# Two-layer recurrent kernel: gates moved to direct sigmoid, cell and memory updates moved to interleaved scans, scale factors unified

A Trainium2 kernel in raw Bass, reviewed for correctness before it was run.

## The reference

~~~python
import numpy as np
import jax
import jax.numpy as jnp
def _softmax(x, axis=-1):
    return jax.nn.softmax(x, axis=axis)
def _gelu(x):
    return jax.nn.gelu(x, approximate=True)
def _silu(x):
    return jax.nn.silu(x)
def _sigmoid(x):
    return jax.nn.sigmoid(x)
def _layernorm(x, axis=-1, eps=1e-05):
    m = jnp.mean(x, axis=axis, keepdims=True)
    v = jnp.var(x, axis=axis, keepdims=True)
    return (x - m) / jnp.sqrt(v + eps)
def _scatter_add(tgt, idx, src, axis=0):
    return tgt.at[idx].add(src)
def _segment_sum(src, seg, n):
    return jax.ops.segment_sum(src, seg, n)
kernel_name = 'mk_cond_resid_d2_seqx_r4_062244'
def setup_inputs(seed: int=0):
    np.random.seed(seed)
    _w = jnp.asarray
    def _rec_inputs():
        import jax
        import jax.numpy as jnp
        _rk = jax.random.key(seed)
        x = -0.000125 + 0.9999 * jax.random.normal(jax.random.fold_in(_rk, 1), (8, 512, 256), jnp.float32)
        _lenS = 512 - jax.random.randint(jax.random.fold_in(_rk, 7), (8,), 0, max(1, 512 // 4) + 1, jnp.int32)
        _lenS2 = 512 - jax.random.randint(jax.random.fold_in(_rk, 8), (8,), 0, max(1, 512 // 4) + 1, jnp.int32)
        cond_1024 = -0.00493535 + 1.00056 * jax.random.normal(jax.random.fold_in(_rk, 11), (8, 256), jnp.float32)
        return (x, cond_1024)
    x, cond_1024 = _rec_inputs()
    def _L0_cond_setup():
        import jax, jax.numpy as jnp
        import numpy as np
        import math
        D = 256
        H = 256
        key = jax.random.key(seed)
        k1, k2, k3, k4 = jax.random.split(key, 4)
        x = jax.random.normal(k1, (64, 128, D), dtype=jnp.float32)
        h0 = jax.random.normal(k2, (64, H), dtype=jnp.float32)
        Wx = jax.random.normal(k3, (D, 4 * H), dtype=jnp.float32) / math.sqrt(D)
        Wh = jax.random.normal(k4, (H, 4 * H), dtype=jnp.float32) / math.sqrt(H)
        b = jnp.zeros((4 * H,), dtype=jnp.float32)
        return {'x': x, 'h0': h0, 'Wx': Wx, 'Wh': Wh, 'b': b}
    _L0_cond_all = _L0_cond_setup()
    _L0_cond_in = {k: v for k, v in _L0_cond_all.items() if k in ('Wx', 'Wh', 'b')}
    del _L0_cond_all
    def _L1_cond_setup():
        import jax, jax.numpy as jnp
        import numpy as np
        INPUT_DIM = 256
        LATENT_DIM = 256
        key = jax.random.key(seed)
        ks = jax.random.split(key, 8)
        B, T = (64, 128)
        concat_dim = INPUT_DIM + LATENT_DIM
        s = lambda fan_in: 1.0 / np.sqrt(fan_in)
        return {'x': jax.random.normal(ks[0], (B, T, INPUT_DIM), dtype=jnp.float32), 'h0': jax.random.normal(ks[1], (B, LATENT_DIM), dtype=jnp.float32), 'w_W': jax.random.uniform(ks[2], (concat_dim, 2 * LATENT_DIM), jnp.float32, -s(concat_dim), s(concat_dim)), 'w_b': jax.random.uniform(ks[3], (2 * LATENT_DIM,), jnp.float32, -s(concat_dim), s(concat_dim)), 'wx_W': jax.random.uniform(ks[4], (INPUT_DIM, LATENT_DIM), jnp.float32, -s(INPUT_DIM), s(INPUT_DIM)), 'wx_b': jax.random.uniform(ks[5], (LATENT_DIM,), jnp.float32, -s(INPUT_DIM), s(INPUT_DIM)), 'wh_W': jax.random.uniform(ks[6], (LATENT_DIM, LATENT_DIM), jnp.float32, -s(LATENT_DIM), s(LATENT_DIM)), 'wh_b': jax.random.uniform(ks[7], (LATENT_DIM,), jnp.float32, -s(LATENT_DIM), s(LATENT_DIM))}
    _L1_cond_all = _L1_cond_setup()
    _L1_cond_in = {k: v for k, v in _L1_cond_all.items() if k in ('w_W', 'w_b', 'wx_W', 'wx_b', 'wh_W', 'wh_b')}
    del _L1_cond_all
    return {'x': x, 'cond_1024': cond_1024, 'L0_cond_Wx': _L0_cond_in['Wx'], 'L0_cond_Wh': _L0_cond_in['Wh'], 'L0_cond_b': _L0_cond_in['b'], 'L1_cond_w_W': _L1_cond_in['w_W'], 'L1_cond_w_b': _L1_cond_in['w_b'], 'L1_cond_wx_W': _L1_cond_in['wx_W'], 'L1_cond_wx_b': _L1_cond_in['wx_b'], 'L1_cond_wh_W': _L1_cond_in['wh_W'], 'L1_cond_wh_b': _L1_cond_in['wh_b']}
def reference(x, cond_1024, L0_cond_Wx, L0_cond_Wh, L0_cond_b, L1_cond_w_W, L1_cond_w_b, L1_cond_wx_W, L1_cond_wx_b, L1_cond_wh_W, L1_cond_wh_b):
    import jax
    import jax.numpy as jnp
    def _L0_cond_ref(x, h0, Wx, Wh, b):
        import jax, jax.numpy as jnp
        import numpy as np
        import math
        D = 256
        H = 256
        Hdim = h0.shape[1]
        xW = jnp.einsum('ntd,dk->ntk', x, Wx) + b
        c0 = jnp.zeros_like(h0)
        def step(carry, xw_t):
            prev_h, prev_c = carry
            a = xw_t + prev_h @ Wh
            i = jax.nn.sigmoid(a[:, :Hdim])
            f = jax.nn.sigmoid(a[:, Hdim:2 * Hdim])
            o = jax.nn.sigmoid(a[:, 2 * Hdim:3 * Hdim])
            g = jnp.tanh(a[:, 3 * Hdim:])
            next_c = f * prev_c + i * g
            next_h = o * jnp.tanh(next_c)
            return ((next_h, next_c), next_h)
        xW_t = jnp.swapaxes(xW, 0, 1)
        _, hs = jax.lax.scan(step, (h0, c0), xW_t)
        hn = jnp.swapaxes(hs, 0, 1)
        return hn
    def _L1_cond_ref(x, h0, w_W, w_b, wx_W, wx_b, wh_W, wh_b):
        import jax, jax.numpy as jnp
        import numpy as np
        INPUT_DIM = 256
        LATENT_DIM = 256
        xT = jnp.swapaxes(x, 0, 1)
        def step(h, x_t):
            fused = jax.nn.sigmoid(jnp.concatenate([x_t, h], axis=-1) @ w_W + w_b)
            hidden_state, output_state = jnp.split(fused, 2, axis=-1)
            memory_state = x_t @ wx_W + wx_b + hidden_state * (h @ wh_W + wh_b)
            h_new = output_state * h + (1.0 - output_state) * jnp.tanh(memory_state)
            return (h_new, h_new)
        _, hs = jax.lax.scan(step, h0, xT)
        return jnp.swapaxes(hs, 0, 1)
    x = x + _L0_cond_ref(x, cond_1024, L0_cond_Wx, L0_cond_Wh, L0_cond_b)
    x = x + _L1_cond_ref(x, cond_1024, L1_cond_w_W, L1_cond_w_b, L1_cond_wx_W, L1_cond_wx_b, L1_cond_wh_W, L1_cond_wh_b)
    return x
_drawn_inputs = setup_inputs
def setup_inputs(seed=0):
    import zlib
    import numpy as np
    out = dict(_drawn_inputs(seed))
    spreads = {'L0_cond_b': (0.0, 0.1)}
    factors = {'L1_cond_w_b': 8.0, 'L1_cond_wh_b': 3.902}
    for name, (base, spread) in spreads.items():
        noise = np.random.default_rng([zlib.crc32(name.encode()), seed]).standard_normal(out[name].shape)
        drawn = base * np.exp(spread * noise) if base else spread * noise
        out[name] = jnp.asarray(drawn.astype(out[name].dtype))
    for name, factor in factors.items():
        out[name] = (out[name] * factor).astype(out[name].dtype)
    return out
~~~

## The kernel before

This version passed the check below.

~~~python
import concourse.bass as bass
from concourse import mybir
from contextlib import ExitStack
def recurrent_layers(nc, x, state0, wx0, wh0, b0, wx1, wh1, b1, out):
    F32 = mybir.dt.float32
    F16 = mybir.dt.float16
    ALU = mybir.AluOpType
    ACT = mybir.ActivationFunctionType
    AX = mybir.AxisListType
    P = 128
    STEPS = 512
    B = 8
    K = 2
    S = K * B
    PART = 2
    SP = K * PART * B
    CH = 4
    CHUNK = CH * S
    BODY = 2 * CH
    LAG = BODY
    M0, M1 = 8, 6
    GI, F, O = [6, 7, 0, 1], [2, 3], [4, 5]
    HID, OUT, CAND, MEM = [0, 1], [2, 3], [4, 5], [4, 5]
    VS = 64.0
    WS = 64.0
    ACC = VS * WS
    ctx = ExitStack()
    with ctx:
        def sb(name, shape, dt=F32):
            return ctx.enter_context(nc.sbuf_tensor(name, shape, dt))
        def sem(name):
            return ctx.enter_context(nc.semaphore(name))
        xs = sb("xs", [P, STEPS * S])
        stage = sb("stage", [P, 2 * K * (M0 + M1) * P])
        WCOLS = {"wx0": M0 * P, "wh0": M0 * P, "wx1": M1 * P, "wh1": M1 * P}
        wparts = {n: sb(n + "_parts", [P, PART, K, c], F16) for n, c in WCOLS.items()}
        NB = M0 + 8
        bias = sb("bias", [P, NB])
        bias_hi = sb("bias_hi", [P, NB], F16)
        bias_lo = sb("bias_lo", [P, NB], F16)
        bias_mv = sb("bias_mv", [P, NB, CH, PART, B], F16)
        ones = sb("ones", [P, P])
        ident = sb("ident", [P, P], F16)
        cond = sb("cond", [P, S])
        x_parts = sb("x_parts", [P, 2, CH, K, PART, B], F16)
        x1_parts = sb("x1_parts", [P, 2, CH, K, PART, B], F16)
        h0_parts = sb("h0_parts", [P, K, PART, B], F16)
        h1_parts = sb("h1_parts", [P, K, PART, B], F16)
        h0_all = sb("h0_all", [P, BODY, S])
        h1_all = sb("h1_all", [P, BODY, S])
        h1_half = sb("h1_half", [P, S])
        z_gi = sb("z_gi", [P, 2 * S])
        z_f = sb("z_f", [P, S])
        z_o = sb("z_o", [P, S])
        gi = sb("gi", [P, 2 * S])
        t_f = sb("t_f", [P, S])
        t_o = sb("t_o", [P, S])
        o_gate = sb("o_gate", [P, S])
        added = sb("added", [P, S])
        kept = sb("kept", [P, S])
        cell = sb("cell", [P, S])
        t_cell = sb("t_cell", [P, S])
        z_hid = sb("z_hid", [P, S])
        z_cand = sb("z_cand", [P, S])
        z_out = sb("z_out", [P, S])
        t_hid = sb("t_hid", [P, S])
        t_out = sb("t_out", [P, S])
        gated = sb("gated", [P, S])
        mem = sb("mem", [P, S])
        keep = sb("keep", [P, S])
        fresh = sb("fresh", [P, S])
        t_mem = sb("t_mem", [P, S])
        new = sb("new", [P, S])
        xm = sb("xm", [P, 2, CH, S])
        def bank(name):
            return ctx.enter_context(nc.psum_tensor(name, [P, 512], F32))
        WIDTH = CH * PART * B
        b_gi = [bank(f"b_gi_out_mem{i}") for i in range(2)]
        b_f = [bank(f"b_f_cand{i}") for i in range(2)]
        b_o = [bank(f"b_o{i}") for i in range(2)]
        b_hid = [bank(f"b_hid{i}") for i in range(2)]
        def cols(banks, first, tiles):
            return [t[:, first * WIDTH:(first + tiles) * WIDTH]
                    .rearrange("p (t m q b) -> p t m q b", t=CH, m=tiles, q=PART) for t in banks]
        s_gi, s_out, s_mem = cols(b_gi, 0, 4), cols(b_gi, 4, 2), cols(b_gi, 6, 2)
        s_f, s_cand = cols(b_f, 0, 2), cols(b_f, 2, 2)
        s_o, s_hid = cols(b_o, 0, 2), cols(b_hid, 0, 2)
        dma_x0, dma_x, dma_small = sem("dma_x0"), sem("dma_x"), sem("dma_small")
        dma_w = {n: sem("dma_" + n) for n in WCOLS}
        out_stored = sem("out_stored")
        ident_set, ident_ready = sem("ident_set"), sem("ident_ready")
        hi_ready, lo_ready = sem("hi_ready"), sem("lo_ready")
        bias_split, bias_ready = sem("bias_split"), sem("bias_ready")
        state_hi, state_ready = sem("state_hi"), sem("state_ready")
        h0_ready, h0_whole = sem("h0_ready"), sem("h0_whole")
        gi_summed, f_summed, o_summed = sem("gi_summed"), sem("f_summed"), sem("o_summed")
        z_gi_ready, z_f_ready, z_o_ready = sem("z_gi_ready"), sem("z_f_ready"), sem("z_o_ready")
        gi_ready, f_ready, t_o_ready, cell_tanh = sem("gi_ready"), sem("f_ready"), sem("t_o_ready"), sem("cell_tanh")
        kept_ready, cell_ready = sem("kept_ready"), sem("cell_ready")
        h1_ready, h1_whole = sem("h1_ready"), sem("h1_whole")
        hid_summed, cand_summed, out_summed = sem("hid_summed"), sem("cand_summed"), sem("out_summed")
        z_hid_ready, z_cand_ready, z_out_ready = sem("z_hid_ready"), sem("z_cand_ready"), sem("z_out_ready")
        t_hid_ready, t_out_ready, mem_tanh = sem("t_hid_ready"), sem("t_out_ready"), sem("mem_tanh")
        gated_ready, mem_ready, new_ready = sem("gated_ready"), sem("mem_ready"), sem("new_ready")
        x_hi, x_split, x_used = sem("x_hi"), sem("x_split"), sem("x_used")
        x1_ready, x1_hi, x1_split, x1_used = sem("x1_ready"), sem("x1_hi"), sem("x1_split"), sem("x1_used")
        mem_summed, xm_ready, out_ready = sem("mem_summed"), sem("xm_ready"), sem("out_ready")
        STAGE_AT, at = {}, 0
        for n, c in WCOLS.items():
            STAGE_AT[n] = at
            at += K * c
        def staged(n):
            return stage[:, STAGE_AT[n]:STAGE_AT[n] + K * WCOLS[n]].rearrange("p (k c) -> p k c", k=K)
        SPLITS = [
            ("wx0", 0, 3 * K * P, WS / 2), ("wx0", 3 * K * P, 4 * K * P, WS),
            ("wh0", 0, 3 * K * P, WS / 4), ("wh0", 3 * K * P, 4 * K * P, WS / 2),
            ("wx1", 0, 2 * K * P, WS / 2), ("wx1", 2 * K * P, 3 * K * P, WS),
            ("wh1", 0, 3 * K * P, WS / 4),
        ]
        DONE = {n: 1 + max(i for i, s in enumerate(SPLITS) if s[0] == n) for n in WCOLS}
        FIRST = 16
        block = ctx.enter_context(nc.Block())
        LOOP_FROM, LOOP_TO = 2 * BODY, STEPS - BODY
        def slots(eng, slot):
            for t in range(LOOP_FROM):
                slot(0, 0, t)
            with eng.Fori(LOOP_FROM // BODY, LOOP_TO // BODY, 1) as turn:
                base, base_c = eng.snap(turn * BODY), eng.snap(turn * (BODY // CH))
                for t in range(BODY):
                    slot(base, base_c, t)
            for t in range(LOOP_TO, STEPS + LAG + 1):
                slot(0, 0, t)
        def when(base, t):
            return None if not isinstance(base, int) else t
        def chunk_of(c0, c):
            return xs[:, bass.ds(c0 * CHUNK + c * CHUNK, CHUNK)]
        def pair(t, par, q):
            return t[:, par].rearrange("p t k q b -> p q (t k) b")[:, q]
        @block.sync
        def _(sp):
            def rows(a, lo, hi):
                return a[:, lo:hi]
            sp.dma_start(staged("wx0"), wx0).then_inc(dma_w["wx0"], 16)
            sp.dma_start(xs[:, 0:FIRST * S], rows(x, 0, FIRST * S)).then_inc(dma_x0, 16)
            sp.dma_start(staged("wh0"), wh0).then_inc(dma_w["wh0"], 16)
            sp.dma_start(staged("wx1"), wx1).then_inc(dma_w["wx1"], 16)
            sp.dma_start(staged("wh1"), wh1).then_inc(dma_w["wh1"], 16)
            sp.dma_start(xs[:, FIRST * S:], rows(x, FIRST * S, STEPS * S)).then_inc(dma_x, 16)
            W = BODY * S
            with sp.Fori(0, STEPS // BODY, 1) as n:
                sp.wait_ge(out_ready, n * 2 + 2)
                sp.dma_start(out[:, bass.ds(n * W, W)], xs[:, bass.ds(n * W, W)]).then_inc(out_stored, 16)
            sp.wait_ge(out_stored, 16 * (STEPS // BODY))
        @block.gpsimd
        def _(pool):
            pool.dma_start(cond[:, :], state0).then_inc(dma_small, 16)
            pool.dma_start(bias[:, 0:M0], b0).then_inc(dma_small, 16)
            pool.dma_start(bias[:, M0:NB], b1).then_inc(dma_small, 16)
            pool.memset(ones[:, :], WS).then_inc(ident_set, 1)
            pool.wait_ge(ident_set, 1)
            pool.affine_select(out=ident[:, :], in_=ones[:, :], compare_op=ALU.is_equal, fill=0.0,
                               base=0, pattern=[[-1, P]], channel_multiplier=1).then_inc(ident_ready, 1)
        @block.scalar
        def _(act):
            def x_high(c, b4):
                act.activation(pair(x_parts, c % 2, 0), chunk_of(b4, c).rearrange("p (a b) -> p a b", b=B),
                               ACT.Copy, scale=VS).then_inc(x_hi, 1)
            act.wait_ge(dma_x0, 16)
            for c in range(2):
                x_high(c, 0)
            for n, lo, hi, f in SPLITS:
                act.wait_ge(dma_w[n], 16)
                act.activation(wparts[n][:, 0, :, lo:hi], staged(n)[:, :, lo:hi], ACT.Copy, scale=f).then_inc(hi_ready, 1)
            def tanh(out_, in_, scale, done):
                act.activation(out_[:, :], in_[:, :], ACT.Tanh, scale=scale).then_inc(done, 1)
            def slot(base, b4, t):
                n = when(base, t)
                u = t - LAG
                c, tt = t // CH, t % CH
                l0 = n is None or n < STEPS
                l1 = n is None or LAG <= n < STEPS + LAG
                if l0:
                    act.wait_ge(z_gi_ready, base + t + 1)
                    tanh(gi, z_gi, 1 / ACC, gi_ready)
                    act.wait_ge(z_f_ready, base + t + 1)
                    tanh(t_f, z_f, 1 / ACC, f_ready)
                    act.wait_ge(z_o_ready, base + t + 1)
                    tanh(t_o, z_o, 1 / ACC, t_o_ready)
                    act.wait_ge(t_o_ready, base + t + 1)
                    act.activation(o_gate[:, :], t_o[:, :], ACT.Copy, bias=VS, scale=VS)
                if l1:
                    act.wait_ge(z_hid_ready, base + u + 1)
                    tanh(t_hid, z_hid, 1 / ACC, t_hid_ready)
                if l0:
                    act.wait_ge(cell_ready, base + t + 1)
                    tanh(t_cell, cell, 0.5, cell_tanh)
                if l1:
                    if n is None or n > LAG:
                        act.wait_ge(h1_whole, base + u)
                        act.activation(h1_half[:, :], h1_all[:, (t - 1) % BODY, :], ACT.Copy, scale=0.5)
                    act.wait_ge(z_out_ready, base + u + 1)
                    tanh(t_out, z_out, 1 / ACC, t_out_ready)
                    act.wait_ge(t_out_ready, base + u + 1)
                    act.activation(fresh[:, :], t_out[:, :], ACT.Copy, bias=VS, scale=-VS)
                if l1:
                    act.wait_ge(mem_ready, base + u + 1)
                    tanh(t_mem, mem, 1 / ACC, mem_tanh)
                if tt == 1 and (n is None or c + 2 < STEPS // CH):
                    act.wait_ge(x_used, b4 + c + 1)
                    x_high(c + 2, b4)
                if tt == 0 and (n is None or 1 <= c <= STEPS // CH):
                    if n is None or c > 2:
                        act.wait_ge(x1_used, b4 + c - 2)
                    act.wait_ge(x1_ready, b4 + c)
                    act.activation(pair(x1_parts, (c - 1) % 2, 0), chunk_of(b4, c - 1).rearrange("p (a b) -> p a b", b=B),
                                   ACT.Copy, scale=VS).then_inc(x1_hi, 1)
            slots(act, slot)
        @block.vector
        def _(dve):
            V = nc.vector
            def parts(t, q):
                return t.rearrange("p k q b -> p q k b")[:, q]
            def add_parts(z, sums, done):
                V.tensor_reduce(z.rearrange("p (m b) -> p m b", b=B), sums.rearrange("p m q b -> p m b q"),
                                AX.X, ALU.add).then_inc(done, 1)
            def heads(t):
                return t.rearrange("p (k b) -> p k b", k=K)
            def steps_of(t, c):
                first = (c % 2) * CH
                return t[:, first:first + CH, :].rearrange("p t s -> p (t s)")
            def one_plus(o, t, by, done=None):
                ins = V.scalar_tensor_tensor(out=o[:, :], in0=t, scalar=1.0, in1=by, op0=ALU.add, op1=ALU.mult)
                if done is not None:
                    ins.then_inc(done, 1)
            dve.wait_ge(dma_small, 48)
            V.memset(cell[:, :], 0.0)
            c3 = cond[:, :].rearrange("p (k b) -> p k b", k=K)
            V.tensor_scalar_mul(parts(h0_parts, 0), c3, 2 * VS)
            V.tensor_scalar_mul(parts(h1_parts, 0), c3, 2 * VS)
            V.tensor_scalar_mul(h1_half[:, :], cond[:, :], VS).then_inc(state_hi, 1)
            for lo, hi, f in ((0, 6, WS / 2), (6, 8, WS), (8, 14, WS / 2), (14, 16, WS)):
                ins = V.tensor_scalar_mul(bias_hi[:, lo:hi], bias[:, lo:hi], f)
            ins.then_inc(bias_split, 1)
            dve.wait_ge(state_hi, 1)
            for h in (h0_parts, h1_parts):
                V.scalar_tensor_tensor(out=parts(h, 1), in0=c3, scalar=2 * VS, in1=parts(h, 0),
                                       op0=ALU.mult, op1=ALU.subtract).then_inc(state_ready, 1)
            dve.wait_ge(bias_split, 1)
            for lo, hi, f in ((0, 6, WS / 2), (6, 8, WS), (8, 14, WS / 2), (14, 16, WS)):
                ins = V.scalar_tensor_tensor(out=bias_lo[:, lo:hi], in0=bias[:, lo:hi], scalar=f,
                                             in1=bias_hi[:, lo:hi], op0=ALU.mult, op1=ALU.subtract)
            ins.then_inc(bias_split, 1)
            dve.wait_ge(bias_split, 2)
            for q, src in ((0, bias_hi), (1, bias_lo)):
                for s in range(CH):
                    ins = V.tensor_copy(bias_mv[:, :, s, q, :], src[:, :].unsqueeze(2).to_broadcast([P, NB, B]))
            ins.then_inc(bias_ready, 1)
            def low(i):
                n, lo, hi, f = SPLITS[i]
                dve.wait_ge(hi_ready, i + 1)
                for k in range(K):
                    ins = V.scalar_tensor_tensor(out=wparts[n][:, 1, k, lo:hi], in0=staged(n)[:, k, lo:hi], scalar=f,
                                                 in1=wparts[n][:, 0, k, lo:hi], op0=ALU.mult, op1=ALU.subtract)
                ins.then_inc(lo_ready, 1)
            def x_low(c, b4):
                dve.wait_ge(x_hi, b4 + c + 1)
                V.scalar_tensor_tensor(out=pair(x_parts, c % 2, 1),
                                       in0=chunk_of(b4, c).rearrange("p (a b) -> p a b", b=B), scalar=VS,
                                       in1=pair(x_parts, c % 2, 0), op0=ALU.mult, op1=ALU.subtract).then_inc(x_split, 1)
            dve.wait_ge(dma_x0, 16)
            for c in range(2):
                x_low(c, 0)
            for i in range(len(SPLITS)):
                low(i)
            dve.wait_ge(dma_x, 16)
            def slot(base, b4, t):
                n = when(base, t)
                u = t - LAG
                i0, i1 = t % BODY, (t - 1) % BODY
                c, tt = t // CH, t % CH
                l0 = n is None or n < STEPS
                l1 = n is None or LAG <= n < STEPS + LAG
                l1_before = n is None or LAG < n <= STEPS + LAG
                more_x = n is None or c + 2 < STEPS // CH
                have_x1 = n is None or 1 <= c <= STEPS // CH
                g0, g1 = c % 2, (c - LAG // CH) % 2
                if l1_before:
                    dve.wait_ge(mem_tanh, base + u)
                    V.tensor_tensor(new[:, :], fresh[:, :], t_mem[:, :], ALU.mult).then_inc(new_ready, 1)
                    dve.wait_ge(new_ready, base + u)
                    V.tensor_tensor(parts(h1_parts, 0), heads(new[:, :]), heads(keep[:, :]), ALU.add)
                    V.tensor_tensor(h1_all[:, i1, :], new[:, :], keep[:, :], ALU.add).then_inc(h1_whole, 1)
                if l0:
                    dve.wait_ge(gi_summed, base + t + 1)
                    add_parts(z_gi[:, :], s_gi[g0][:, tt], z_gi_ready)
                if l1_before:
                    dve.wait_ge(h1_whole, base + u)
                    V.tensor_tensor(parts(h1_parts, 1), heads(h1_all[:, i1, :]), parts(h1_parts, 0),
                                    ALU.subtract).then_inc(h1_ready, 1)
                if l0:
                    dve.wait_ge(f_summed, base + t + 1)
                    add_parts(z_f[:, :], s_f[g0][:, tt], z_f_ready)
                here = chunk_of(b4, c - 1) if have_x1 else None
                if tt == 0 and have_x1:
                    V.scalar_tensor_tensor(out=here, in0=steps_of(h0_all, c - 1), scalar=1 / (2 * VS), in1=here,
                                           op0=ALU.mult, op1=ALU.add).then_inc(x1_ready, 1)
                if tt == 1 and have_x1:
                    dve.wait_ge(x1_hi, b4 + c)
                    V.scalar_tensor_tensor(out=pair(x1_parts, (c - 1) % 2, 1), in0=here.rearrange("p (a b) -> p a b", b=B),
                                           scalar=VS, in1=pair(x1_parts, (c - 1) % 2, 0), op0=ALU.mult,
                                           op1=ALU.subtract).then_inc(x1_split, 1)
                if tt == 2 and more_x:
                    x_low(c + 2, b4)
                if (tt == 3 and (n is None or 3 <= c)) or (n is not None and n == STEPS + LAG):
                    result = chunk_of(b4, c - 3)
                    V.scalar_tensor_tensor(out=result, in0=steps_of(h1_all, c - 3), scalar=1 / (2 * VS), in1=result,
                                           op0=ALU.mult, op1=ALU.add).then_inc(out_ready, 1)
                if l0:
                    dve.wait_ge(o_summed, base + t + 1)
                    add_parts(z_o[:, :], s_o[g0][:, tt], z_o_ready)
                    dve.wait_ge(gi_ready, base + t + 1)
                    one_plus(added, gi[:, S:2 * S], gi[:, 0:S])
                    dve.wait_ge(f_ready, base + t + 1)
                    one_plus(kept, t_f[:, :], cell[:, :], kept_ready)
                if l1:
                    dve.wait_ge(hid_summed, base + u + 1)
                    add_parts(z_hid[:, :], s_hid[g1][:, tt], z_hid_ready)
                if l0:
                    dve.wait_ge(kept_ready, base + t + 1)
                    V.scalar_tensor_tensor(out=cell[:, :], in0=kept[:, :], scalar=0.5, in1=added[:, :],
                                           op0=ALU.mult, op1=ALU.add).then_inc(cell_ready, 1)
                if l1:
                    dve.wait_ge(cand_summed, base + u + 1)
                    add_parts(z_cand[:, :], s_cand[g1][:, tt], z_cand_ready)
                    dve.wait_ge(z_cand_ready, base + u + 1)
                    dve.wait_ge(out_summed, base + u + 1)
                    add_parts(z_out[:, :], s_out[g1][:, tt], z_out_ready)
                    dve.wait_ge(t_hid_ready, base + u + 1)
                    one_plus(gated, t_hid[:, :], z_cand[:, :], gated_ready)
                if l0:
                    dve.wait_ge(cell_tanh, base + t + 1)
                    V.tensor_tensor(parts(h0_parts, 0), heads(o_gate[:, :]), heads(t_cell[:, :]), ALU.mult)
                    V.tensor_tensor(h0_all[:, i0, :], o_gate[:, :], t_cell[:, :], ALU.mult).then_inc(h0_whole, 1)
                if l1:
                    dve.wait_ge(gated_ready, base + u + 1)
                    V.tensor_tensor(mem[:, :], gated[:, :], xm[:, c % 2, tt, :], ALU.add).then_inc(mem_ready, 1)
                if l0:
                    dve.wait_ge(h0_whole, base + t + 1)
                    V.tensor_tensor(parts(h0_parts, 1), heads(h0_all[:, i0, :]), parts(h0_parts, 0),
                                    ALU.subtract).then_inc(h0_ready, 1)
                if l1:
                    dve.wait_ge(t_out_ready, base + u + 1)
                    one_plus(keep, t_out[:, :], h1_half[:, :])
                if tt == 2 and have_x1:
                    dve.wait_ge(mem_summed, b4 + c)
                    V.tensor_reduce(xm[:, (c - 1) % 2].rearrange("p t (m b) -> p (t m) b", b=B),
                                    s_mem[(c - 1) % 2].rearrange("p t m q b -> p (t m) b q"), AX.X, ALU.add).then_inc(xm_ready, 1)
            slots(dve, slot)
        @block.tensor
        def _(pe):
            def mm(o, w, rhs, start=False):
                return nc.tensor.matmul(o, w, rhs, start=start, stop=True, skip_group_check=True)
            def tile(n, q, k, m):
                return wparts[n][:, q, k, m * P:(m + 1) * P]
            def first_layer(par):
                return [(s_gi[par], j, "gi", m, m) for j, m in enumerate(GI)] + \
                       [(s_f[par], j, "f", m, m) for j, m in enumerate(F)] + \
                       [(s_o[par], j, "o", m, m) for j, m in enumerate(O)]
            def second_layer(par):
                return [(s_mem[par], j, "gi", m, M0 + 6 + j) for j, m in enumerate(MEM)] + \
                       [(s_hid[par], j, "hid", m, M0 + m) for j, m in enumerate(HID)] + \
                       [(s_out[par], j, "gi", m, M0 + m) for j, m in enumerate(OUT)] + \
                       [(s_cand[par], j, "f", None, M0 + m) for j, m in enumerate(CAND)]
            def inputs(rows, matrix, values, begun):
                for sums, j, in_bank, m, b in rows:
                    o = sums[:, :, j].rearrange("p t q b -> p t (q b)")
                    ins = mm(o, ident[:, :], bias_mv[:, b].rearrange("p t q b -> p t (q b)"), in_bank not in begun)
                    begun.add(in_bank)
                    if m is None:
                        continue
                    for q in range(PART):
                        for k in range(K):
                            ins = mm(o, tile(matrix, q, k, m), values[:, :, k].rearrange("p t q b -> p t (q b)"))
                return ins
            def recurrent(sums, tiles, matrix, h):
                for j, m in enumerate(tiles):
                    for q in range(PART):
                        for k in range(K):
                            ins = mm(sums[:, j].rearrange("p q b -> p (q b)"), tile(matrix, q, k, m),
                                     h[:, k].rearrange("p q b -> p (q b)"))
                return ins
            pe.wait_ge(ident_ready, 1)
            pe.wait_ge(bias_ready, 1)
            pe.wait_ge(hi_ready, DONE["wx0"])
            pe.wait_ge(lo_ready, DONE["wx0"])
            pe.wait_ge(x_split, 1)
            inputs(first_layer(0), "wx0", x_parts[:, 0], set()).then_inc(x_used, 1)
            pe.wait_ge(hi_ready, len(SPLITS))
            pe.wait_ge(lo_ready, len(SPLITS))
            pe.wait_ge(state_ready, 2)
            def slot(base, b4, t):
                n = when(base, t)
                u = t - LAG
                c, tt = t // CH, t % CH
                g0, g1 = c % 2, (c - LAG // CH) % 2
                if n is None or n < STEPS:
                    if n != 0:
                        pe.wait_ge(h0_ready, base + t)
                    recurrent(s_gi[g0][:, tt], GI, "wh0", h0_parts).then_inc(gi_summed, 1)
                    recurrent(s_f[g0][:, tt], F, "wh0", h0_parts).then_inc(f_summed, 1)
                    recurrent(s_o[g0][:, tt], O, "wh0", h0_parts).then_inc(o_summed, 1)
                if n is None or LAG <= n < STEPS + LAG:
                    if n != LAG:
                        pe.wait_ge(h1_ready, base + u)
                    recurrent(s_hid[g1][:, tt], HID, "wh1", h1_parts).then_inc(hid_summed, 1)
                    if n is None or n < STEPS:
                        pe.wait_ge(z_f_ready, base + t + 1)
                    recurrent(s_cand[g1][:, tt], CAND, "wh1", h1_parts).then_inc(cand_summed, 1)
                    recurrent(s_out[g1][:, tt], OUT, "wh1", h1_parts).then_inc(out_summed, 1)
                more = n is None or c + 1 < STEPS // CH
                other = (c + 1) % 2
                if more and tt == 0:
                    pe.wait_ge(x_split, b4 + c + 2)
                    inputs(first_layer(other)[:4], "wx0", x_parts[:, other], set())
                if more and tt == 1:
                    inputs(first_layer(other)[4:], "wx0", x_parts[:, other], {"gi"}).then_inc(x_used, 1)
                if n is None or 1 <= c <= STEPS // CH:
                    rows = second_layer(other)
                    begun = {"gi", "f"} if more else set()
                    if tt == 2:
                        pe.wait_ge(x1_split, b4 + c)
                        inputs(rows[:2], "wx1", x1_parts[:, other], begun).then_inc(mem_summed, 1)
                        inputs(rows[2:4], "wx1", x1_parts[:, other], begun)
                    if tt == 3:
                        pe.wait_ge(xm_ready, b4 + c)
                        inputs(rows[4:], "wx1", x1_parts[:, other], begun | {"gi"}).then_inc(x1_used, 1)
            slots(pe, slot)
def kernel(x, cond_1024, L0_cond_Wx, L0_cond_Wh, L0_cond_b, L1_cond_w_W, L1_cond_w_b,
           L1_cond_wx_W, L1_cond_wx_b, L1_cond_wh_W, L1_cond_wh_b):
    import numpy as np
    import concourse.bacc as bacc
    from concourse import mybir as _mybir
    from concourse.bass_utils import run_bass_kernel_spmd
    n, steps, d = x.shape
    p, k = 128, d // 128
    def matrix(w):
        w = np.asarray(w)
        return np.ascontiguousarray(w.reshape(k, p, -1).transpose(1, 0, 2))
    def column(b):
        return np.asarray(b).reshape(-1, p).T
    w_W = np.asarray(L1_cond_w_W)
    arrays = {
        "x": np.ascontiguousarray(np.asarray(x).reshape(n, steps, k, p).transpose(3, 1, 2, 0)).reshape(p, -1),
        "state0": np.ascontiguousarray(np.asarray(cond_1024).reshape(n, k, p).transpose(2, 1, 0)).reshape(p, -1),
        "wx0": matrix(L0_cond_Wx), "wh0": matrix(L0_cond_Wh),
        "b0": np.ascontiguousarray(column(L0_cond_b)),
        "wx1": matrix(np.concatenate([w_W[:d], np.asarray(L1_cond_wx_W)], axis=1)),
        "wh1": matrix(np.concatenate([w_W[d:], np.asarray(L1_cond_wh_W)], axis=1)),
        "b1": np.ascontiguousarray(np.concatenate(
            [column(L1_cond_w_b), column(L1_cond_wh_b), column(L1_cond_wx_b)], axis=1)),
    }
    nc = bacc.Bacc("TRN2", target_bir_lowering=False, num_devices=1)
    args = [nc.dram_tensor(name, a.shape, _mybir.dt.float32, kind="ExternalInput").ap() for name, a in arrays.items()]
    out = nc.dram_tensor("out", [p, steps * k * n], _mybir.dt.float32, kind="ExternalOutput").ap()
    recurrent_layers(nc, *args, out)
    r = run_bass_kernel_spmd(nc, [arrays], core_ids=[0])
    got = np.asarray(r.results[0]["out"]).reshape(p, steps, k, n)
    return np.ascontiguousarray(got.transpose(3, 1, 2, 0)).reshape(n, steps, d)
~~~

## The change

The change shortens the per-step dependency chain of both recurrent layers. ScalarE now computes the gates directly with `Sigmoid`, so the half-scaled weights and the `1 + tanh` corrections go away, and every matrix and bias is scaled by the same `WS`. The cell update `f*c + i*g` and the memory update `hid*cand + xm` each become one `tensor_tensor_scan` over interleaved pairs, with zero factors at even positions so that each pair restarts the recurrence. The low half of layer two's state is also produced earlier, so that TensorE can start its recurrent products sooner.

~~~diff
--- before.py
+++ after.py
@@ -47,32 +47,27 @@
         h0_parts = sb("h0_parts", [P, K, PART, B], F16)
         h1_parts = sb("h1_parts", [P, K, PART, B], F16)
         h0_all = sb("h0_all", [P, BODY, S])
         h1_all = sb("h1_all", [P, BODY, S])
-        h1_half = sb("h1_half", [P, S])
         z_gi = sb("z_gi", [P, 2 * S])
         z_f = sb("z_f", [P, S])
         z_o = sb("z_o", [P, S])
-        gi = sb("gi", [P, 2 * S])
-        t_f = sb("t_f", [P, S])
-        t_o = sb("t_o", [P, S])
+        g_new = sb("g_new", [P, S])
+        i_gate = sb("i_gate", [P, S])
         o_gate = sb("o_gate", [P, S])
-        added = sb("added", [P, S])
-        kept = sb("kept", [P, S])
-        cell = sb("cell", [P, S])
+        cell_pairs = [sb(f"cell_pairs{i}", [P, 2 * S + 2]) for i in range(2)]
+        f_pairs = sb("f_pairs", [P, 2 * S])
         t_cell = sb("t_cell", [P, S])
         z_hid = sb("z_hid", [P, S])
-        z_cand = sb("z_cand", [P, S])
         z_out = sb("z_out", [P, S])
-        t_hid = sb("t_hid", [P, S])
-        t_out = sb("t_out", [P, S])
-        gated = sb("gated", [P, S])
-        mem = sb("mem", [P, S])
+        mem_pairs = sb("mem_pairs", [P, 2, CH, S, 2])
+        hid_pairs = sb("hid_pairs", [P, 2 * S])
+        mem = sb("mem", [P, 2 * S])
+        u_gate = sb("u_gate", [P, S])
         keep = sb("keep", [P, S])
         fresh = sb("fresh", [P, S])
         t_mem = sb("t_mem", [P, S])
         new = sb("new", [P, S])
-        xm = sb("xm", [P, 2, CH, S])
         def bank(name):
             return ctx.enter_context(nc.psum_tensor(name, [P, 512], F32))
         WIDTH = CH * PART * B
         b_gi = [bank(f"b_gi_out_mem{i}") for i in range(2)]
@@ -89,20 +84,21 @@
         dma_w = {n: sem("dma_" + n) for n in WCOLS}
         out_stored = sem("out_stored")
         ident_set, ident_ready = sem("ident_set"), sem("ident_ready")
         hi_ready, lo_ready = sem("hi_ready"), sem("lo_ready")
+        factors_zero = sem("factors_zero")
         bias_split, bias_ready = sem("bias_split"), sem("bias_ready")
         state_hi, state_ready = sem("state_hi"), sem("state_ready")
         h0_ready, h0_whole = sem("h0_ready"), sem("h0_whole")
         gi_summed, f_summed, o_summed = sem("gi_summed"), sem("f_summed"), sem("o_summed")
         z_gi_ready, z_f_ready, z_o_ready = sem("z_gi_ready"), sem("z_f_ready"), sem("z_o_ready")
-        gi_ready, f_ready, t_o_ready, cell_tanh = sem("gi_ready"), sem("f_ready"), sem("t_o_ready"), sem("cell_tanh")
-        kept_ready, cell_ready = sem("kept_ready"), sem("cell_ready")
+        gi_ready, f_ready, cell_tanh = sem("gi_ready"), sem("f_ready"), sem("cell_tanh")
+        added_ready, cell_ready = sem("added_ready"), sem("cell_ready")
         h1_ready, h1_whole = sem("h1_ready"), sem("h1_whole")
         hid_summed, cand_summed, out_summed = sem("hid_summed"), sem("cand_summed"), sem("out_summed")
         z_hid_ready, z_cand_ready, z_out_ready = sem("z_hid_ready"), sem("z_cand_ready"), sem("z_out_ready")
-        t_hid_ready, t_out_ready, mem_tanh = sem("t_hid_ready"), sem("t_out_ready"), sem("mem_tanh")
-        gated_ready, mem_ready, new_ready = sem("gated_ready"), sem("mem_ready"), sem("new_ready")
+        hid_ready, out_gate_ready, mem_tanh = sem("hid_ready"), sem("out_gate_ready"), sem("mem_tanh")
+        mem_ready, new_ready = sem("mem_ready"), sem("new_ready")
         x_hi, x_split, x_used = sem("x_hi"), sem("x_split"), sem("x_used")
         x1_ready, x1_hi, x1_split, x1_used = sem("x1_ready"), sem("x1_hi"), sem("x1_split"), sem("x1_used")
         mem_summed, xm_ready, out_ready = sem("mem_summed"), sem("xm_ready"), sem("out_ready")
         STAGE_AT, at = {}, 0
@@ -110,14 +106,9 @@
             STAGE_AT[n] = at
             at += K * c
         def staged(n):
             return stage[:, STAGE_AT[n]:STAGE_AT[n] + K * WCOLS[n]].rearrange("p (k c) -> p k c", k=K)
-        SPLITS = [
-            ("wx0", 0, 3 * K * P, WS / 2), ("wx0", 3 * K * P, 4 * K * P, WS),
-            ("wh0", 0, 3 * K * P, WS / 4), ("wh0", 3 * K * P, 4 * K * P, WS / 2),
-            ("wx1", 0, 2 * K * P, WS / 2), ("wx1", 2 * K * P, 3 * K * P, WS),
-            ("wh1", 0, 3 * K * P, WS / 4),
-        ]
+        SPLITS = [("wx0", 0, 4 * K * P), ("wh0", 0, 4 * K * P), ("wx1", 0, 3 * K * P), ("wh1", 0, 3 * K * P)]
         DONE = {n: 1 + max(i for i, s in enumerate(SPLITS) if s[0] == n) for n in WCOLS}
         FIRST = 16
         block = ctx.enter_context(nc.Block())
         LOOP_FROM, LOOP_TO = 2 * BODY, STEPS - BODY
@@ -135,8 +126,12 @@
         def chunk_of(c0, c):
             return xs[:, bass.ds(c0 * CHUNK + c * CHUNK, CHUNK)]
         def pair(t, par, q):
             return t[:, par].rearrange("p t k q b -> p q (t k) b")[:, q]
+        def odd(t):
+            return t[:, :].rearrange("p (s two) -> p s two", two=2)[:, :, 1]
+        def cell_of(t):
+            return cell_pairs[t % 2][:, 1:1 + 2 * S].rearrange("p (s two) -> p s two", two=2)[:, :, 0]
         @block.sync
         def _(sp):
             def rows(a, lo, hi):
                 return a[:, lo:hi]
@@ -155,8 +150,10 @@
         def _(pool):
             pool.dma_start(cond[:, :], state0).then_inc(dma_small, 16)
             pool.dma_start(bias[:, 0:M0], b0).then_inc(dma_small, 16)
             pool.dma_start(bias[:, M0:NB], b1).then_inc(dma_small, 16)
+            pool.memset(f_pairs[:, :], 0.0)
+            pool.memset(hid_pairs[:, :], 0.0).then_inc(factors_zero, 1)
             pool.memset(ones[:, :], WS).then_inc(ident_set, 1)
             pool.wait_ge(ident_set, 1)
             pool.affine_select(out=ident[:, :], in_=ones[:, :], compare_op=ALU.is_equal, fill=0.0,
                                base=0, pattern=[[-1, P]], channel_multiplier=1).then_inc(ident_ready, 1)
@@ -167,45 +164,42 @@
                                ACT.Copy, scale=VS).then_inc(x_hi, 1)
             act.wait_ge(dma_x0, 16)
             for c in range(2):
                 x_high(c, 0)
-            for n, lo, hi, f in SPLITS:
+            for n, lo, hi in SPLITS:
                 act.wait_ge(dma_w[n], 16)
-                act.activation(wparts[n][:, 0, :, lo:hi], staged(n)[:, :, lo:hi], ACT.Copy, scale=f).then_inc(hi_ready, 1)
-            def tanh(out_, in_, scale, done):
-                act.activation(out_[:, :], in_[:, :], ACT.Tanh, scale=scale).then_inc(done, 1)
+                act.activation(wparts[n][:, 0, :, lo:hi], staged(n)[:, :, lo:hi], ACT.Copy, scale=WS).then_inc(hi_ready, 1)
+            act.wait_ge(factors_zero, 1)
+            def tanh(out_, in_, scale=1 / ACC):
+                return act.activation(out_, in_, ACT.Tanh, scale=scale)
+            def sigmoid(out_, in_, scale=1 / ACC):
+                return act.activation(out_, in_, ACT.Sigmoid, scale=scale)
             def slot(base, b4, t):
                 n = when(base, t)
                 u = t - LAG
                 c, tt = t // CH, t % CH
                 l0 = n is None or n < STEPS
                 l1 = n is None or LAG <= n < STEPS + LAG
                 if l0:
                     act.wait_ge(z_gi_ready, base + t + 1)
-                    tanh(gi, z_gi, 1 / ACC, gi_ready)
+                    tanh(g_new[:, :], z_gi[:, 0:S])
+                    sigmoid(i_gate[:, :], z_gi[:, S:2 * S]).then_inc(gi_ready, 1)
                     act.wait_ge(z_f_ready, base + t + 1)
-                    tanh(t_f, z_f, 1 / ACC, f_ready)
+                    sigmoid(odd(f_pairs), z_f[:, :]).then_inc(f_ready, 1)
                     act.wait_ge(z_o_ready, base + t + 1)
-                    tanh(t_o, z_o, 1 / ACC, t_o_ready)
-                    act.wait_ge(t_o_ready, base + t + 1)
-                    act.activation(o_gate[:, :], t_o[:, :], ACT.Copy, bias=VS, scale=VS)
+                    sigmoid(o_gate[:, :], z_o[:, :])
                 if l1:
                     act.wait_ge(z_hid_ready, base + u + 1)
-                    tanh(t_hid, z_hid, 1 / ACC, t_hid_ready)
+                    sigmoid(odd(hid_pairs), z_hid[:, :]).then_inc(hid_ready, 1)
                 if l0:
                     act.wait_ge(cell_ready, base + t + 1)
-                    tanh(t_cell, cell, 0.5, cell_tanh)
+                    tanh(t_cell[:, :], cell_of(t + 1), 1.0).then_inc(cell_tanh, 1)
                 if l1:
-                    if n is None or n > LAG:
-                        act.wait_ge(h1_whole, base + u)
-                        act.activation(h1_half[:, :], h1_all[:, (t - 1) % BODY, :], ACT.Copy, scale=0.5)
                     act.wait_ge(z_out_ready, base + u + 1)
-                    tanh(t_out, z_out, 1 / ACC, t_out_ready)
-                    act.wait_ge(t_out_ready, base + u + 1)
-                    act.activation(fresh[:, :], t_out[:, :], ACT.Copy, bias=VS, scale=-VS)
-                if l1:
+                    sigmoid(u_gate[:, :], z_out[:, :]).then_inc(out_gate_ready, 1)
+                    sigmoid(fresh[:, :], z_out[:, :], -1 / ACC)
                     act.wait_ge(mem_ready, base + u + 1)
-                    tanh(t_mem, mem, 1 / ACC, mem_tanh)
+                    tanh(t_mem[:, :], odd(mem)).then_inc(mem_tanh, 1)
                 if tt == 1 and (n is None or c + 2 < STEPS // CH):
                     act.wait_ge(x_used, b4 + c + 1)
                     x_high(c + 2, b4)
                 if tt == 0 and (n is None or 1 <= c <= STEPS // CH):
@@ -224,43 +218,38 @@
                 V.tensor_reduce(z.rearrange("p (m b) -> p m b", b=B), sums.rearrange("p m q b -> p m b q"),
                                 AX.X, ALU.add).then_inc(done, 1)
             def heads(t):
                 return t.rearrange("p (k b) -> p k b", k=K)
+            def pairs_of(t):
+                return cell_pairs[t % 2][:, 1:1 + 2 * S].rearrange("p (s two) -> p s two", two=2)
             def steps_of(t, c):
                 first = (c % 2) * CH
                 return t[:, first:first + CH, :].rearrange("p t s -> p (t s)")
-            def one_plus(o, t, by, done=None):
-                ins = V.scalar_tensor_tensor(out=o[:, :], in0=t, scalar=1.0, in1=by, op0=ALU.add, op1=ALU.mult)
-                if done is not None:
-                    ins.then_inc(done, 1)
             dve.wait_ge(dma_small, 48)
-            V.memset(cell[:, :], 0.0)
-            c3 = cond[:, :].rearrange("p (k b) -> p k b", k=K)
-            V.tensor_scalar_mul(parts(h0_parts, 0), c3, 2 * VS)
-            V.tensor_scalar_mul(parts(h1_parts, 0), c3, 2 * VS)
-            V.tensor_scalar_mul(h1_half[:, :], cond[:, :], VS).then_inc(state_hi, 1)
-            for lo, hi, f in ((0, 6, WS / 2), (6, 8, WS), (8, 14, WS / 2), (14, 16, WS)):
-                ins = V.tensor_scalar_mul(bias_hi[:, lo:hi], bias[:, lo:hi], f)
-            ins.then_inc(bias_split, 1)
+            for pairs in cell_pairs:
+                V.memset(pairs[:, :], 0.0)
+            c3 = heads(cond[:, :])
+            V.tensor_scalar_mul(parts(h0_parts, 0), c3, VS)
+            V.tensor_scalar_mul(parts(h1_parts, 0), c3, VS)
+            V.tensor_scalar_mul(h1_all[:, (LAG - 1) % BODY, :], cond[:, :], VS).then_inc(state_hi, 1)
+            V.tensor_scalar_mul(bias_hi[:, :], bias[:, :], WS).then_inc(bias_split, 1)
             dve.wait_ge(state_hi, 1)
             for h in (h0_parts, h1_parts):
-                V.scalar_tensor_tensor(out=parts(h, 1), in0=c3, scalar=2 * VS, in1=parts(h, 0),
+                V.scalar_tensor_tensor(out=parts(h, 1), in0=c3, scalar=VS, in1=parts(h, 0),
                                        op0=ALU.mult, op1=ALU.subtract).then_inc(state_ready, 1)
             dve.wait_ge(bias_split, 1)
-            for lo, hi, f in ((0, 6, WS / 2), (6, 8, WS), (8, 14, WS / 2), (14, 16, WS)):
-                ins = V.scalar_tensor_tensor(out=bias_lo[:, lo:hi], in0=bias[:, lo:hi], scalar=f,
-                                             in1=bias_hi[:, lo:hi], op0=ALU.mult, op1=ALU.subtract)
-            ins.then_inc(bias_split, 1)
+            V.scalar_tensor_tensor(out=bias_lo[:, :], in0=bias[:, :], scalar=WS, in1=bias_hi[:, :],
+                                   op0=ALU.mult, op1=ALU.subtract).then_inc(bias_split, 1)
             dve.wait_ge(bias_split, 2)
             for q, src in ((0, bias_hi), (1, bias_lo)):
                 for s in range(CH):
                     ins = V.tensor_copy(bias_mv[:, :, s, q, :], src[:, :].unsqueeze(2).to_broadcast([P, NB, B]))
             ins.then_inc(bias_ready, 1)
             def low(i):
-                n, lo, hi, f = SPLITS[i]
+                n, lo, hi = SPLITS[i]
                 dve.wait_ge(hi_ready, i + 1)
                 for k in range(K):
-                    ins = V.scalar_tensor_tensor(out=wparts[n][:, 1, k, lo:hi], in0=staged(n)[:, k, lo:hi], scalar=f,
+                    ins = V.scalar_tensor_tensor(out=wparts[n][:, 1, k, lo:hi], in0=staged(n)[:, k, lo:hi], scalar=WS,
                                                  in1=wparts[n][:, 0, k, lo:hi], op0=ALU.mult, op1=ALU.subtract)
                 ins.then_inc(lo_ready, 1)
             def x_low(c, b4):
                 dve.wait_ge(x_hi, b4 + c + 1)
@@ -285,26 +274,24 @@
                 have_x1 = n is None or 1 <= c <= STEPS // CH
                 g0, g1 = c % 2, (c - LAG // CH) % 2
                 if l1_before:
                     dve.wait_ge(mem_tanh, base + u)
-                    V.tensor_tensor(new[:, :], fresh[:, :], t_mem[:, :], ALU.mult).then_inc(new_ready, 1)
+                    V.scalar_tensor_tensor(out=new[:, :], in0=fresh[:, :], scalar=VS, in1=t_mem[:, :],
+                                           op0=ALU.mult, op1=ALU.mult).then_inc(new_ready, 1)
                     dve.wait_ge(new_ready, base + u)
                     V.tensor_tensor(parts(h1_parts, 0), heads(new[:, :]), heads(keep[:, :]), ALU.add)
                     V.tensor_tensor(h1_all[:, i1, :], new[:, :], keep[:, :], ALU.add).then_inc(h1_whole, 1)
-                if l0:
-                    dve.wait_ge(gi_summed, base + t + 1)
-                    add_parts(z_gi[:, :], s_gi[g0][:, tt], z_gi_ready)
-                if l1_before:
                     dve.wait_ge(h1_whole, base + u)
                     V.tensor_tensor(parts(h1_parts, 1), heads(h1_all[:, i1, :]), parts(h1_parts, 0),
                                     ALU.subtract).then_inc(h1_ready, 1)
                 if l0:
+                    dve.wait_ge(gi_summed, base + t + 1)
+                    add_parts(z_gi[:, :], s_gi[g0][:, tt], z_gi_ready)
                     dve.wait_ge(f_summed, base + t + 1)
                     add_parts(z_f[:, :], s_f[g0][:, tt], z_f_ready)
                 here = chunk_of(b4, c - 1) if have_x1 else None
                 if tt == 0 and have_x1:
-                    V.scalar_tensor_tensor(out=here, in0=steps_of(h0_all, c - 1), scalar=1 / (2 * VS), in1=here,
-                                           op0=ALU.mult, op1=ALU.add).then_inc(x1_ready, 1)
+                    V.tensor_tensor(here, steps_of(h0_all, c - 1), here, ALU.add).then_inc(x1_ready, 1)
                 if tt == 1 and have_x1:
                     dve.wait_ge(x1_hi, b4 + c)
                     V.scalar_tensor_tensor(out=pair(x1_parts, (c - 1) % 2, 1), in0=here.rearrange("p (a b) -> p a b", b=B),
                                            scalar=VS, in1=pair(x1_parts, (c - 1) % 2, 0), op0=ALU.mult,
@@ -312,49 +299,50 @@
                 if tt == 2 and more_x:
                     x_low(c + 2, b4)
                 if (tt == 3 and (n is None or 3 <= c)) or (n is not None and n == STEPS + LAG):
                     result = chunk_of(b4, c - 3)
-                    V.scalar_tensor_tensor(out=result, in0=steps_of(h1_all, c - 3), scalar=1 / (2 * VS), in1=result,
+                    V.scalar_tensor_tensor(out=result, in0=steps_of(h1_all, c - 3), scalar=1 / VS, in1=result,
                                            op0=ALU.mult, op1=ALU.add).then_inc(out_ready, 1)
                 if l0:
                     dve.wait_ge(o_summed, base + t + 1)
                     add_parts(z_o[:, :], s_o[g0][:, tt], z_o_ready)
                     dve.wait_ge(gi_ready, base + t + 1)
-                    one_plus(added, gi[:, S:2 * S], gi[:, 0:S])
-                    dve.wait_ge(f_ready, base + t + 1)
-                    one_plus(kept, t_f[:, :], cell[:, :], kept_ready)
+                    V.tensor_tensor(pairs_of(t)[:, :, 1], i_gate[:, :], g_new[:, :], ALU.mult).then_inc(added_ready, 1)
                 if l1:
                     dve.wait_ge(hid_summed, base + u + 1)
                     add_parts(z_hid[:, :], s_hid[g1][:, tt], z_hid_ready)
                 if l0:
-                    dve.wait_ge(kept_ready, base + t + 1)
-                    V.scalar_tensor_tensor(out=cell[:, :], in0=kept[:, :], scalar=0.5, in1=added[:, :],
-                                           op0=ALU.mult, op1=ALU.add).then_inc(cell_ready, 1)
+                    dve.wait_ge(added_ready, base + t + 1)
+                    dve.wait_ge(f_ready, base + t + 1)
+                    V.tensor_tensor_scan(out=cell_pairs[(t + 1) % 2][:, 0:2 * S], data0=f_pairs[:, :],
+                                         data1=cell_pairs[t % 2][:, 1:1 + 2 * S], initial=0.0,
+                                         op0=ALU.mult, op1=ALU.add).then_inc(cell_ready, 1)
                 if l1:
                     dve.wait_ge(cand_summed, base + u + 1)
-                    add_parts(z_cand[:, :], s_cand[g1][:, tt], z_cand_ready)
-                    dve.wait_ge(z_cand_ready, base + u + 1)
+                    V.tensor_reduce(mem_pairs[:, g1, tt, :, 0].rearrange("p (m b) -> p m b", b=B),
+                                    s_cand[g1][:, tt].rearrange("p m q b -> p m b q"), AX.X, ALU.add).then_inc(z_cand_ready, 1)
                     dve.wait_ge(out_summed, base + u + 1)
                     add_parts(z_out[:, :], s_out[g1][:, tt], z_out_ready)
-                    dve.wait_ge(t_hid_ready, base + u + 1)
-                    one_plus(gated, t_hid[:, :], z_cand[:, :], gated_ready)
+                    dve.wait_ge(z_cand_ready, base + u + 1)
+                    dve.wait_ge(hid_ready, base + u + 1)
+                    V.tensor_tensor_scan(out=mem[:, :], data0=hid_pairs[:, :],
+                                         data1=mem_pairs[:, g1, tt].rearrange("p s two -> p (s two)"), initial=0.0,
+                                         op0=ALU.mult, op1=ALU.add).then_inc(mem_ready, 1)
                 if l0:
                     dve.wait_ge(cell_tanh, base + t + 1)
-                    V.tensor_tensor(parts(h0_parts, 0), heads(o_gate[:, :]), heads(t_cell[:, :]), ALU.mult)
+                    V.scalar_tensor_tensor(out=parts(h0_parts, 0), in0=heads(o_gate[:, :]), scalar=VS,
+                                           in1=heads(t_cell[:, :]), op0=ALU.mult, op1=ALU.mult)
                     V.tensor_tensor(h0_all[:, i0, :], o_gate[:, :], t_cell[:, :], ALU.mult).then_inc(h0_whole, 1)
                 if l1:
-                    dve.wait_ge(gated_ready, base + u + 1)
-                    V.tensor_tensor(mem[:, :], gated[:, :], xm[:, c % 2, tt, :], ALU.add).then_inc(mem_ready, 1)
+                    dve.wait_ge(out_gate_ready, base + u + 1)
+                    V.tensor_tensor(keep[:, :], u_gate[:, :], h1_all[:, i1, :], ALU.mult)
                 if l0:
                     dve.wait_ge(h0_whole, base + t + 1)
-                    V.tensor_tensor(parts(h0_parts, 1), heads(h0_all[:, i0, :]), parts(h0_parts, 0),
-                                    ALU.subtract).then_inc(h0_ready, 1)
-                if l1:
-                    dve.wait_ge(t_out_ready, base + u + 1)
-                    one_plus(keep, t_out[:, :], h1_half[:, :])
+                    V.scalar_tensor_tensor(out=parts(h0_parts, 1), in0=heads(h0_all[:, i0, :]), scalar=VS,
+                                           in1=parts(h0_parts, 0), op0=ALU.mult, op1=ALU.subtract).then_inc(h0_ready, 1)
                 if tt == 2 and have_x1:
                     dve.wait_ge(mem_summed, b4 + c)
-                    V.tensor_reduce(xm[:, (c - 1) % 2].rearrange("p t (m b) -> p (t m) b", b=B),
+                    V.tensor_reduce(mem_pairs[:, (c - 1) % 2, :, :, 1].rearrange("p t (m b) -> p (t m) b", b=B),
                                     s_mem[(c - 1) % 2].rearrange("p t m q b -> p (t m) b q"), AX.X, ALU.add).then_inc(xm_ready, 1)
             slots(dve, slot)
         @block.tensor
         def _(pe):
~~~

## The check

The check is the build for the chip, then a run in the instruction-level simulator with its race detector on. The run must end, and the outputs must be finite and agree with the reference within bounds. The ways it can end:

A. it passes
B. a data race: two accesses to the same memory (SBUF, PSUM or DRAM) that nothing orders, a PSUM bank conflict among them
C. a semaphore race: a wait that different increments can meet, or an increment or clear that is not ordered with a wait and can change what the wait sees
D. deadlock or hang: instructions wait on each other for ever, whether the build finds the cycle, the simulator stops, or the run times out
E. NaN or inf turns up in an output or on the way
F. wrong values: finite, but they differ from the reference by more than the check allows
G. a read of memory that was never written or still holds another tile's data, or an access out of bounds
H. the build refuses the kernel: no space, an operand or instruction that the hardware rules do not allow, or a check of the builder such as low-precision accumulation
I. the chip stops the program with an error

## The review, before the run

**Scan layout (the place that deserves least trust).** `cell_pairs[i]` has 34 columns. `pairs_of(t)` starts at column 1, so cell s is at 1+2s and the product i·g at 2+2s.
- With factors `[0, f0, 0, f1, …]` and data `[c0, a0, c1, a1, …]`, an even step gives c_s and an odd step gives f_s·c_s + a_s.
- The output goes to columns `0:2 * S` of the other buffer. The new cell therefore lands at 1+2s, exactly where `cell_of(t + 1)` and the next scan look.
- Column 32 is not written by the scan, but `added` writes 2, 4, …, 32 before each read. Both buffers are memset first.
- `BODY` is 8, so static parity `t % 2` holds in the dynamic loop.

**Order on `cell_pairs`.**
- `added` at t+1 writes the buffer that ScalarE's cell tanh read at t. It waits for `gi_ready` t+2, which ScalarE posts after that tanh. ScalarE had waited for `cell_ready`, so the overlap with the preceding scan is ordered too.
- The scan waits for `added_ready` and `f_ready`. `added_ready` comes from a later VectorE instruction than the preceding scan, so the old cell has landed.

**Zero factors.** GpSimd clears `f_pairs`, then `hid_pairs` with `factors_zero`. ScalarE waits on it before writing the odd columns, and VectorE inherits the order through `f_ready` and `hid_ready`. The first memset carries no increment. The later one on the same in-order engine covers it, as the uncounted `o_gate` write was already covered by `cell_tanh`.

**Memory scan.** `mem_pairs[:, g1, tt, :, 0]` gets the candidate, and column 1 gets the input part from parity `(c - 1) % 2` one chunk earlier. `g1` equals c % 2, the parity the old `xm` read. The first read at t=8 uses data written at t=6. `z_cand_ready` and `hid_ready` precede the scan.

**ScalarE buffers reused.**
- `g_new`, `i_gate`, `f_pairs`, `o_gate`, `hid_pairs` and `u_gate` are rewritten only after a z semaphore that VectorE posts after its last read.
- `fresh` and `t_mem` are read at the top of slot t+1, before that slot's `z_out_ready` and `mem_ready`.
- `z_out` is now read twice, and the next write follows VectorE's wait on `mem_tanh`.

**State.** `h1_all[:, (LAG - 1) % BODY, :]` is slot 7, and `keep` at t=8 reads `i1` = 7. Later, `i1` is the row just written and waited for through `h1_whole`. `keep` is consumed after `new_ready`, a later VectorE increment. PE has finished reading `h1_parts` because `out_summed` was waited for, and `h0_parts` because `o_summed` was.

**PSUM banks.** TensorE code is unchanged. `z_gi` still precedes `z_f`, so `pe.wait_ge(z_f_ready, base + t + 1)` still keeps out and cand writes off banks being read. `z_cand` and `z_out` still precede `h0_ready`. Moving `h1_ready` ahead of `z_gi` only releases hid writes, which go to a different bank. The mem read is still held by `xm_ready`.

**Deadlock.** ScalarE's order is gi, f, o, hid, cell, out, mem. VectorE's order supplies each operand before it waits for the matching result. Each per-step semaphore has one producer and one increment per active step: 512 per layer. `SPLITS` has four entries, `DONE["wx0"]` is 1, and waits use `len(SPLITS)`.

**Numerics.** Every product is 64·64 = `ACC`: VS·x or VS·h times WS·w, and WS identity times WS·b. `h0_all` is unscaled and added directly to x. `h1_all` is VS·h and is divided by VS. `fresh` is sigmoid(−z), which is 1−u. GI order gives g first and i second, matching the two activations. The fp16 hi/lo split is kept, with no overflow (weights near 18, state below a few hundred). The Trainium skill's ScalarE page lists tanh inside the sigmoid set, so both functions are available together.

**Build.** The strided views split and merge consistently: t step 32 equals 2·16. All operands start at partition 0, and each reduction takes one PSUM input. The remaining doubt is the scan's operand rules and its recurrence order (factor times state, then add), which no line here proves.

A 0.88, B 0.04, C 0.01, D 0.01, E 0.005, F 0.025, G 0.01, H 0.015, I 0.005.
Forecast: A.

## The result

The version passed the check.

## Why

The check passed. No run with a part left out is shown, so the slips below are derived from the code and marked as not run.

**The scan's layout.** The factors are `[0, f0, 0, f1, …]` and the data, columns `1:1 + 2 * S`, are `[c0, a0, c1, a1, …]`.
- An even step drops the running state and loads c_s. An odd step gives f_s·c_s + a_s.
- The output goes to columns `0:2 * S` of the other buffer, so output 1+2s lands in column 1+2s. `cell_of(t + 1)` and the next `data1` look for the cell there.
- Column 32 lies outside the output. Like the other even columns from 2, it is written by the `added_ready` product before each scan.
- With the output at column 1 instead, each new cell would sit in the product's column and be overwritten (not run).

**The zero factors.** `pool.memset(f_pairs[:, :], 0.0)` and the `hid_pairs` memset stand before `factors_zero`. ScalarE waits on that semaphore before its first `odd(f_pairs)` write, and VectorE reads after `f_ready` or `hid_ready`. Without the memsets, the scans would read even columns that nothing ever writes (not run).

**Two cell buffers.** At t+1 the product writes columns 2, 4, …, 32 of the buffer that the scan at t filled.
- It waits for `gi_ready` at t+2. ScalarE posts that after the cell tanh of step t, which itself waited for `cell_ready`.
- The scan then waits for `added_ready` and `f_ready`.
- Parity stays static in the loop because `BODY` is 8, which is even.

**Memory pairs.** At `tt == 2` of chunk c, the input part for chunk c−1 goes to parity `(c - 1) % 2`.
- Layer two reads it in chunk c+1, where `g1` is (c+1)−2 modulo 2, the same parity.
- The first write is at t=6 and the first read at t=8.
- `z_cand_ready` and `hid_ready` stand before each memory scan. The next write of `mem` follows the wait on `mem_tanh`.

**Scales.** Weights, biases and inputs all meet at 64·64 = `ACC`.
- `h0_all` is unscaled and added directly to x. `h1_all` holds VS·h and leaves through `1 / VS`.
- `fresh` times VS and `u_gate` times `h1_all` are both in VS units.
- `GI = [6, 7, 0, 1]` puts g first, which matches tanh on `z_gi[:, 0:S]` and sigmoid on the rest.
- Keeping the old `1 / (2 * VS)` at the output would halve layer two's contribution (not run).

**The initial state.** The first `keep`, at t=8, reads row 7, which `h1_all[:, (LAG - 1) % BODY, :]` filled. Step 7 of layer two overwrites that row at t=16.

**The earlier `h1_ready`.** While layer one runs, it frees only the `hid` products, which write `b_hid`. The cand and out products still stand behind `pe.wait_ge(z_f_ready, base + t + 1)`, and VectorE posts that after its `z_gi` read. After layer one's last step that wait is absent, and no `z_gi` or `z_f` read remains.

**What the pass settles and what it leaves.** It settles that the builder accepts the scan's operands and that the simulator applies factor times state, then add; another recurrence should have shown as wrong values. It does not show the error margin, the gain in time, or which of the slips the race detector would have named.

## On a chip

The Trainium skill's ScalarE page gives table budgets of 40 and 4 ULP for `Sigmoid` and `Tanh`, and its sigmoid set also holds tanh. How `tensor_tensor_scan` behaves on silicon with these interleaved operands is not shown by any run above. No time on a chip is shown either.

## The review in hindsight

The forecast was right. The deciding step was placing the scan by column number: "The new cell therefore lands at 1+2s, exactly where `cell_of(t + 1)` and the next scan look." Together with the remark that column 32 is written by the product instead, it closed the likeliest source of wrong values.

The second useful step was following each reused buffer to the semaphore that frees it. An example is the product at t+1, held back by `gi_ready`, which ScalarE posts only after the earlier cell tanh.

The review named the scan's operand rules and recurrence order as the one thing no line proved. That was a fair place for the remaining doubt, and only the run could close it.

## What to carry to other kernels

When an elementwise update becomes a scan over interleaved pairs, number every column: where each factor, datum and result lies, which columns the output misses, and who writes those before the next read. Check that the constant positions are filled, that nothing overwrites them later, and that every other writer and every reader is held until then.

When scale factors change, follow each stored quantity to all its readers and confirm that the units agree at every addition. When a producer's signal moves earlier, list which writes it releases and which banks they reach.
